# A change to a kernel

A Trainium2 kernel in raw Bass. Each change is traced through the code before it is run; then its result is given, and at the end why.

## The inputs

The reference program's inputs, by name, type and shape:

~~~text
x: float32 [32, 112, 256]
ctx_512: float32 [32, 375, 128]
g_xattn: float32 [1]
g_ffn: float32 [1]
L0_xattn_Wq: float32 [256, 1024]
L0_xattn_Wk: float32 [128, 1024]
L0_xattn_Wv: float32 [128, 1024]
L0_xattn_Wo: float32 [1024, 256]
L0_xattn_bo: float32 [256]
L0_ffn_router_w: float32 [256, 14]
L0_ffn_rms_w: float32 [14, 256]
L0_ffn_w1: float32 [14, 256, 512]
L0_ffn_w2: float32 [14, 512, 256]
L0_ffn_rms_w_s: float32 [2, 256]
L0_ffn_w1_s: float32 [2, 256, 512]
L0_ffn_w2_s: float32 [2, 512, 256]
~~~

## The kernel

This version passes the check below. Parts that the changes do not touch are left out, as marked.

~~~python
from contextlib import ExitStack
import numpy as np
import concourse.bass as bass
from concourse import mybir
ALU = mybir.AluOpType
ACT = mybir.ActivationFunctionType
F32 = mybir.dt.float32
F32R = mybir.dt.float32r
I32 = mybir.dt.int32
U32 = mybir.dt.uint32
AX = mybir.AxisListType.X
P = 128
B, N, D = 32, 112, 256
M, C = 375, 128
MC, MP = 3, 125
MW = M + 1
H, HD = 16, 64
PAIRS = B // 2
HW_ROW = D + 1
E, HID, TOPK, SHARED = 14, 512, 2, 2
TOK = B * N
# ... lines 22 to 29 left out
    eng.nop(nofuse=True)
def fuse_weights(nc, io, sb, banks, ctx):
    if True:
        def sem(name):
            return ctx.enter_context(nc.semaphore(name))
# ... lines 35 to 39 left out
        ident_ok, zeroed = sem("ident_ok"), sem("ident_zeroed")
        turned, turned_dve, turned_act = sem("weights_turned"), sem("turned_dve"), sem("turned_act")
# ... lines 42 to 49 stand in the diff
            sp.dma_start(wq[:], io["Wq"].rearrange("(k p) n -> p k n", p=P)).then_inc(w_in[1], 16)
            sp.dma_start(wv[:], io["Wv"]).then_inc(w_in[2], 16)
# ... lines 52 to 54 left out
            sp.dma_start(sb["bo"][:], io["bo"].partition_broadcast(N)).then_inc(bias_in, 16)
        def gpsimd(pool):
            nc.gpsimd.memset(sb["ident"][:], 0.0).then_inc(zeroed, 1)
# ... lines 58 to 68 stand in the diff
            pool.wait_ge(pad_ok, 4)
        def gpsimd_bias(pool):
            pool.wait_ge(bias_in, 16)
            pool.wait_ge(tanh_ok, 1)
            nc.gpsimd.tensor_scalar(sb["bo"][:], sb["bo"][:], sb["tanh_g"][0:N, 0:1], None, ALU.mult).then_inc(bias_ok, 1)
            pool.wait_ge(bias_ok, 1)
# ... lines 75 to 88 left out
                    last = nc.tensor.transpose(banks[i][:, j * P:(j + 1) * P], src, sb["ident"][:])
# ... lines 90 to 112 left out
        def scalar(act):
# ... lines 114 to 120 left out
            for i in range(16):
                act.wait_ge(fused, i + 1)
                scale = HD ** -0.5 if i < 8 else sb["tanh_g"][:, 0:1]
# ... lines 124 to 129 left out
        def vector(dve):
            dve.wait_ge(tanh_ok, 1)
            for i in range(16):
                dve.wait_ge(fused_hi, i + 1)
                scale = HD ** -0.5 if i < 8 else sb["tanh_g"][:, 0:1]
# ... lines 135 to 140 left out
    for at, parts in ((0, 2), (2 * HID, 4)):
# ... lines 142 to 144 left out
def attend(nc, io, sb, banks):
    with ExitStack() as ctx:
        def buf(name, shape, dt=F32):
            return ctx.enter_context(nc.sbuf_tensor(name, shape, dt))
        def sem(name):
            return ctx.enter_context(nc.semaphore(name))
# ... lines 151 to 163 left out
        for name, shape in (("wk", [P, H * HD]), ("wq", [P, 2, H * HD]), ("wv", [P, H * HD]), ("wo", [P, 8, D]),
                            ("wkT", [P, 8, P]), ("wqT", [P, 8, 2, P]), ("wvT", [P, 8, P])):
# ... lines 166 to 179 left out
        we_in = buf("we_in", [P, WSIZE])
        we = buf("we_split", [P, 2 * WSIZE], F32R)
# ... lines 182 to 188 stand in the diff
        h_stored = [sem(f"h_stored{b}") for b in range(2)]
        res_ready, kv_hi_ready, kv_lo_ready = sem("res_ready"), sem("kv_hi_ready"), sem("kv_lo_ready")
# ... lines 191 to 205 left out
        ident = sb["ident"]
# ... lines 207 to 234 left out
        block = ctx.enter_context(nc.Block())
# ... lines 236 to 241 left out
        def _(sp):
# ... lines 243 to 274 left out
            def store(bi, b):
                sp.wait_ge(h_ready, 2 * bi + 2)
                apart(sp)
                sp.dma_start(io["x2_rows"][bass.ds(bi * N, N)], x2[:, b, :]).then_inc(x_stored[b], 16)
                sp.dma_start(io["h_rows"][bass.ds(bi * N, N)], hrow[:, b, :]).then_inc(h_stored[b], 16)
# ... lines 280 to 282 left out
            for k in range(2):
                sp.dma_start(rms_all[:, :, k], io["rms_w"][:, k * P:(k + 1) * P].rearrange("e p -> p e"),
                             allow_slow_non_contiguous=True).then_inc(rms_landed, 16)
# ... lines 286 to 295 stand in the diff
                if not last:
# ... lines 297 to 307 left out
                if not first and not last:
# ... lines 309 to 325 stand in the diff
        @block.gpsimd
# ... lines 327 to 583 left out
        def _(dve):
# ... lines 585 to 610 left out
            def turned(p, s):
                dve.wait_ge(pT_hi, steps(p, s) + 1)
                at = (s // 4) % 2, slice(None), slice((s % 4) * N, (s % 4 + 1) * N)
# ... lines 614 to 699 left out
            ln2_stats(last, 1)
# ... lines 701 to 717 stand in the diff
def by_group(rows, g):
    return rows[4 * P * g:4 * P * (g + 1)].rearrange("(p t) d -> p t d", t=4)
def shared_hidden(nc, sb, g, e, j, bank):
    for n, (k, (w, h)) in enumerate((k, q) for k in range(2) for q in PRODUCTS):
        last = nc.tensor.matmul(bank[:, :], sb["w1s_" + w][:, e, k, j * P:(j + 1) * P], hT_of(sb, h, g)[:, k, :],
                                start=n == 0, stop=n == 5)
# ... lines 724 to 726 left out
        last = nc.tensor.matmul(bank[:, (t % 2) * D:(t % 2 + 1) * D], hid[h][:, e, j, t * P:(t + 1) * P],
                                sb["w2s_" + w][:, e, j, :], start=n == 0, stop=n == 11)
    return last
def front(nc, io, sb, banks, ctx):
    if True:
        def buf(name, shape, dt=F32):
            return ctx.enter_context(nc.sbuf_tensor("front_" + name, shape, dt))
        def sem(name):
            sb["sem_" + name] = ctx.enter_context(nc.semaphore("front_" + name))
            return sb["sem_" + name]
        h_in = [sb[f"h_in{g}"] for g in range(GROUPS)]
        w1_in, w2_in = sb["w1_in"], sb["w2_in"]
# ... lines 739 to 742 left out
        both, pos, scan = tie, prob, [logit, scan1]
        code_i = buf("code_i", [P, E], I32)
        code = buf("code", [P, E])
        rowmax = buf("rowmax", [P, TILES])
        rowsum = buf("rowsum", [P, TILES])
# ... lines 748 to 767 stand in the diff
        rw_landed, rw_hi, rw_lo = sem("rw_landed"), sem("rw_hi"), sem("rw_lo")
# ... lines 769 to 782 stand in the diff
        def sync(sp):
            def load_h(g):
                sp.dma_start(h_in[g][:], by_group(io["h_rows"], g)).then_inc(h_landed[g], 16)
            def load_weights(e):
                sp.dma_start(rms_s[:, e, :], io["rms_w_s"][e].rearrange("(k p) -> p k", p=P),
# ... lines 788 to 797 stand in the diff
            load_weights(0)
            for g in range(4, GROUPS):
# ... lines 800 to 817 stand in the diff
        def gpsimd(pool):
            nc.gpsimd.iota(code_i[:], pattern=[[-1, E]], base=E, channel_multiplier=0).then_inc(code_made, 1)
            nc.gpsimd.memset(ones[:], 1.0).then_inc(consts, 1)
            nc.gpsimd.memset(above[:], 1.0).then_inc(consts, 1)
            pool.wait_ge(consts, 2)
            nc.gpsimd.affine_select(out=above[:], in_=above[:], compare_op=ALU.is_ge, fill=0.0, base=-1,
                                    pattern=[[1, P]], channel_multiplier=-1).then_inc(consts, 1)
            nc.gpsimd.memset(smaller[:], 1.0).then_inc(consts, 1)
            pool.wait_ge(consts, 4)
# ... lines 827 to 847 stand in the diff
                if g >= 2:
# ... lines 849 to 888 left out
            def output(i):
                e = items[i][1]
                pe.wait_ge(hid_lo_ok, 4 * i + 4)
                for t in range(4):
                    if i > 0 and t % 2 == 0:
                        pe.wait_ge(acc_done, 4 * (i - 1) + t + 2)
# ... lines 895 to 897 left out
            def count_tokens():
                pe.wait_ge(consts, 3)
                pe.wait_ge(step, 1)
# ... lines 901 to 912 stand in the diff
            pe.wait_ge(acc_done, 4 * len(items))
        def weight_parts():
            for e in range(2):
                for k in range(2):
                    yield e, {q: sb["w1s_" + q][:, e, k, :] for q in ("hi", "lo")}, w1_in[:, e, k, :], rms_s[:, e, k:k + 1]
# ... lines 918 to 940 left out
        def vector(dve):
# ... lines 942 to 984 left out
            def gate_pick(k):
# ... lines 986 to 989 left out
                nc.vector.tensor_tensor(pick[k][:], codes, wide(first_code), ALU.is_equal).then_inc(gate, 1)
                if k == 0:
                    dve.wait_ge(gate, n + 2)
                    nc.vector.scalar_tensor_tensor(out=prob[:], in0=pick[0][:], scalar=-2.0, in1=prob[:], op0=ALU.mult,
                                                   op1=ALU.add).then_inc(gate, 1)
            def gate_weights():
                nc.vector.scalar_tensor_tensor(out=rowsum[:], in0=top[0][:], scalar=TOP_EPS, in1=top[1][:], op0=ALU.add,
                                               op1=ALU.add).then_inc(gate, 1)
# ... lines 998 to 1007 stand in the diff
                dve.wait_ge(consts, 6)
                nc.vector.tensor_copy(tile_f[:], tile_i[:]).then_inc(step, 1)
                nc.vector.memset(scan[0][:, 0:1, :], 0.0).then_inc(step, 1)
            def plan_count():
                dve.wait_ge(counted, 2)
                total = COUNT_BANK[1][:, 0:TILES * E].rearrange("p (t e) -> p t e", e=E)
                nc.vector.tensor_copy(scan[0][:, 1:TILES, :], total[:, 0:TILES - 1, :]).then_inc(step, 1)
# ... lines 1015 to 1046 left out
            def plan_slots():
                n = 24
                dve.wait_ge(step, n)
                for k in range(TOPK):
# ... lines 1051 to 1059 stand in the diff
                                        offset[0:1, :].unsqueeze(1).to_broadcast([1, SLOT_TILES, E]), ALU.is_ge
                                        ).then_inc(step, 1)
                nc.vector.tensor_scalar(free_f[:], offset[0:1, :], 1.0, None, ALU.add).then_inc(step, 1)
                dve.wait_ge(step, 29)
                nc.vector.tensor_reduce(owner[:], begun[:], AX, ALU.add).then_inc(step, 1)
# ... lines 1065 to 1096 left out
            def accumulate(i, t):
                g, e = items[i]
                if e == 0 and t == 0 and g in (0, 2):
                    dve.wait_ge(acc_landed[g > 1], 16 * (5 if g else 2))
                dve.wait_ge(o_done, 2 * i + t // 2 + 1)
                if e:
                    dve.wait_ge(acc_done, 4 * i + t - 3)
                out = O_BANK[t // 2][:, (t % 2) * D:(t % 2 + 1) * D]
                nc.vector.tensor_tensor(acc[:, 4 * g + t, :], out, acc[:, 4 * g + t, :], ALU.add).then_inc(acc_done, 1)
# ... lines 1106 to 1143 left out
            for t in range(4):
                accumulate(2, t)
            plan_owner()
            for i in range(4, len(items)):
                for j in range(4):
# ... lines 1149 to 1154 stand in the diff
        return {"sync": sync, "gpsimd": gpsimd, "tensor": tensor, "scalar": scalar, "vector": vector}
def load_experts(sp, io, sb, experts):
    for e in experts:
        sp.dma_start(sb["weights"][:, e % RING, :].bitcast(F32), io["w_split"][e]).then_inc(sb["w_landed"][e % RING], 16)
def routed_experts(nc, io, sb, banks, ctx):
    if True:
        def sem(name):
# ... lines 1162 to 1188 stand in the diff
            for e in range(RING):
                sp.wait_ge(sb["w_landed"][e % RING], 16 * (e // RING) + 16)
                sp.nop(nofuse=True).then_inc(w_ready, 1)
            for e in range(RING, E):
                gone = sp.value_load(free_at[0:1, e - RING + 1:e - RING + 2], min_val=1, max_val=SLOT_TILES + 1)
                sp.wait_ge(o_done, gone)
                apart(sp)
                load_experts(sp, io, sb, [e])
# ... lines 1197 to 1214 stand in the diff
            for k in range(2):
                last = nc.tensor.transpose(HT_BANK[b][:, k * P:(k + 1) * P], h_in[:, t % HB, k * P:(k + 1) * P],
                                           sb["ident"][:])
            last.then_inc(h_turned, 1)
        def tensor(pe):
# ... lines 1220 to 1233 left out
                    last = nc.tensor.transpose(T_BANK[b][:, j * P:(j + 1) * P], hs[:, b, j * P:(j + 1) * P], sb["ident"][:])
                last.then_inc(hid_turned, 1)
            def output(t, slot):
# ... lines 1237 to 1240 left out
                for j in range(4):
                    at = 4 * HID + 2 * j * D
                    nc.tensor.matmul(O_BANK[b][:, :], hidT["hi"][:, b, j, :], part(slot, at, 2 * D), start=j == 0,
                                     stop=j == 3, skip_group_check=True)
                for j in range(4):
                    at = 4 * HID + 2 * j * D
# ... lines 1247 to 1250 left out
            slots = {}
# ... lines 1252 to 1261 left out
        def scalar(act):
# ... lines 1263 to 1268 left out
            def silu(t):
# ... lines 1270 to 1273 left out
                nc.scalar.activation(hs[:, b, :], H_BANK[b][:, :], ACT.Silu).then_inc(silu_ready, 1)
            def hidden_hi(t):
# ... lines 1276 to 1278 left out
                    act.wait_ge(o_done, t)
                nc.scalar.copy(hidT["hi"][:, b, :, :], T_BANK[b][:, :].rearrange("p (j n) -> p j n", j=4)).then_inc(hidT_hi, 1)
# ... lines 1281 to 1290 stand in the diff
                    silu(t)
                if t + 1 < SLOT_TILES:
                    rows_hi(t + 1)
                if 1 <= t <= SLOT_TILES:
# ... lines 1295 to 1304 stand in the diff
            dve.wait_ge(w_ready, e + 1)
# ... lines 1306 to 1308 left out
        def vector(dve):
            def hidden_lo(t):
                b = t % 2
                dve.wait_ge(hidT_hi, t + 1)
                nc.vector.tensor_tensor(hidT["lo"][:, b, :, :], T_BANK[b][:, :].rearrange("p (j n) -> p j n", j=4),
# ... lines 1314 to 1322 stand in the diff
                if 1 <= t <= SLOT_TILES:
# ... lines 1324 to 1329 left out
def shared_after(nc, io, sb, banks, ctx):
    if True:
        def sem(name):
            return ctx.enter_context(nc.semaphore("after_" + name))
        hs, hid = sb["silu"], {q: sb["hid_" + q] for q in ("hi", "lo")}
        acc, y_all = sb["acc"], sb["y_all"]
        y_landed = [sem(f"y_landed{g}") for g in range(GROUPS)]
        y_added, out_stored = sem("y_added"), sem("out_stored")
        h_done, silu_done, hid_hi_ok, hid_lo_ok = sem("h_done"), sem("silu_done"), sem("hid_hi"), sem("hid_lo")
# ... lines 1339 to 1369 stand in the diff
                pe.wait_ge(hid_lo_ok, 4 * i + 4)
                if i >= 2:
                    pe.wait_ge(acc_done, 4 * (i - 2) + 4)
                for t in range(4):
                    last = shared_output(nc, sb, hid, e, t, O_BANK[2 * e + t // 2])
# ... lines 1375 to 1384 left out
        def scalar(act):
            for i, (g, e) in enumerate(items):
                for j in range(4):
# ... lines 1388 to 1390 left out
                    nc.scalar.activation(hs[:, j % 2, :], H_BANK[j][:, :], ACT.Silu).then_inc(silu_done, 1)
# ... lines 1392 to 1394 left out
                    nc.scalar.copy(hid["hi"][:, e, j, :], hs[:, j % 2, :]).then_inc(hid_hi_ok, 1)
# ... lines 1396 to 1409 stand in the diff
                for j in range(4):
# ... lines 1411 to 1418 stand in the diff
    with ExitStack() as ctx:
        sb["w_landed"] = [ctx.enter_context(nc.semaphore(f"place{i}_landed")) for i in range(RING)]
        def over(place, size, buffers):
            at = 0
            for name, shape, dt in buffers:
                sb[name] = nc.alloc_sbuf_tensor_at("over_" + name, shape, dt, offset=place + 4 * at)
                at += -(-int(np.prod(shape[1:])) // 8) * 8
            assert at <= size, (at, size)
# ... lines 1427 to 1446 stand in the diff
        second = routed_experts(nc, io, sb, banks, ctx)
        third = shared_after(nc, io, sb, banks, ctx)
        block = ctx.enter_context(nc.Block())
        @block.sync
# ... lines 1451 to 1465 left out
        @block.vector
        def _(dve):
# ... lines 1468 to 1474 stand in the diff
def build(nc, io):
    scratch(nc, io)
    with ExitStack() as ctx:
        def keep(name, shape, dt=F32):
            return ctx.enter_context(nc.sbuf_tensor("keep_" + name, shape, dt))
        sb = {n: keep(n, s, dt) for n, s, dt in KEPT}
        banks = [ctx.enter_context(nc.psum_tensor(f"bank{i}", [P, 512], F32)) for i in range(8)]
        with ExitStack() as ctx2:
# ... lines 1483 to 1485 left out
            attend(nc, io, sb, banks)
        for n, s, dt in MIX_BUFS:
# ... lines 1488 to 1504 stand in the diff
            ("w2s_hi", [P, SHARED, 4, D], F32R), ("w2s_lo", [P, SHARED, 4, D], F32R)]
# ... lines 1506 to 1513 left out
    arrays, io = {}, {}
# ... lines 1515 to 1517 left out
        io[short] = nc.dram_tensor("in_" + short, a.shape, mybir.dt.from_np(a.dtype), kind="ExternalInput").ap()
# ... lines 1519 to 1522 left out
~~~

## The check

Each version is built for the chip and then run in the instruction-level simulator with its race detector on. The run must end, and the outputs must be finite and agree with the reference within bounds. A version can fail by a data race, a semaphore race, a deadlock, NaN or inf, wrong values, a read of memory that it has not written, or a refusal by the build. The simulator fills memory that was never written with NaN and refuses most reads of bytes that still belong to an earlier tile. The race detector takes semaphore waits and drains, with what follows from them, as order. Queue order serves between TensorE's matmuls and transposes, except in the row-tile case below; on another engine it does not order a compute instruction's write after an earlier compute instruction's read, whatever the distance. It also counts as data races, when nothing orders them, two engines on one PSUM bank and 32-partition quadrant, reads included; two matmuls from different row tiles of one tiling mode into one bank and quadrant; and two Pool instructions in which different Q7 cores both read or both write the same 16 partitions, the cores being counted from each operand's start partition. A wait on an engine's compute instruction covers its earlier compute instructions. Most reads of SBUF or PSUM bytes last written under another tensor's name are refused, padding included.

## Change 1, to the kernel above

~~~diff
--- before.py
+++ after.py
@@ -42,8 +42,7 @@
         fused, fused_hi, fused_lo = sem("fused"), sem("fused_hi"), sem("fused_lo")
         sb["fused_lo"] = fused_lo
         tanh_ok, pad_ok = sem("tanh_ok"), sem("pad_ok")
-        bias_in, bias_ok, fill_ok = sem("bias_in"), sem("bias_ok"), sem("fill_ok")
-        sb["zeroed"], sb["fill_ok"] = zeroed, fill_ok
+        bias_in, bias_ok = sem("bias_in"), sem("bias_ok")
         groups = [(4 * i + par, 4 * i + par + 2) for i in range(4) for par in (0, 1)]
         def sync(sp):
             sp.dma_start(wk[:], io["Wk"]).then_inc(w_in[0], 16)
@@ -58,11 +57,6 @@
             pool.wait_ge(zeroed, 1)
             nc.gpsimd.affine_select(out=sb["ident"][:], in_=sb["ident"][:], compare_op=ALU.not_equal, fill=1.0,
                                     base=0, pattern=[[-1, P]], channel_multiplier=1).then_inc(ident_ok, 1)
-            nc.gpsimd.memset(sb["fill"][:], 0.0).then_inc(zeroed, 1)
-            nc.gpsimd.iota(sb["spare"][:], pattern=[[P, SLOT_TILES]], base=TOPK * TOK, channel_multiplier=1
-                           ).then_inc(fill_ok, 1)
-            pool.wait_ge(zeroed, 2)
-            pool.wait_ge(fill_ok, 1)
             for part in ("kvT_hi", "kvT_lo"):
                 for b in range(2):
                     nc.gpsimd.memset(sb[part][:, b, M:MW].bitcast(F32), 0.0).then_inc(pad_ok, 1)
@@ -182,7 +176,7 @@
         rms_e = buf("rms_e", [P, 2])
         rms_all = buf("rms_all", [P, E, 2])
         hrow = buf("hrow", [N, 2, HW_ROW])
-        x_landed, slots_filled = sem("x_landed"), sem("slots_filled")
+        x_landed = sem("x_landed")
         res_landed = [sem(f"res_landed{b}") for b in range(2)]
         kv_landed = [sem(f"kv_landed{b}") for b in range(2)]
         x_stored = [sem(f"x_stored{b}") for b in range(2)]
@@ -286,10 +280,6 @@
             load_kv(0, 1)
             load_res(0, 0)
             load_res(0, 1)
-            sp.wait_ge(sb["zeroed"], 2)
-            sp.wait_ge(sb["fill_ok"], 1)
-            empty = sb["fill"][:].unsqueeze(1).to_broadcast([P, SLOT_TILES, ROW])
-            sp.dma_start(io["sorted"].rearrange("(t p) d -> p t d", p=P), empty).then_inc(slots_filled, 16)
             load_x(1)
             def body(p, jobs):
                 first, last = isinstance(p, int) and p == 0, XT not in jobs
@@ -309,17 +299,12 @@
                     store_expert(p - 1)
                 store(2 * p, 0)
             body(0, FULL)
-            sp.wait_ge(slots_filled, 16)
-            spare_rows = io["sorted"].rearrange("(t p) d -> p t d", p=P)[:, :, D:D + 1]
-            sp.dma_start(spare_rows, sb["spare"][:].bitcast(F32).unsqueeze(2), allow_slow_non_contiguous=True
-                         ).then_inc(slots_filled, 16)
             with sp.Fori(1, PAIRS - 2) as p:
                 body(p, FULL)
             body(PAIRS - 2, FULL)
             body(PAIRS - 1, LAST)
             store(B - 1, 1)
             sp.wait_ge(we_stored, 16 * E)
-            sp.wait_ge(slots_filled, 32)
             for b in range(2):
                 sp.wait_ge(x_stored[b], 16 * PAIRS)
                 sp.wait_ge(h_stored[b], 16 * PAIRS)
@@ -701,17 +686,20 @@
             ln2_aggregate(last, 1)
             ln2_apply(last, 1)
 SHARED_BUFS = [("ident", [P, P], F32), ("tanh_g", [P, 2], F32), ("bo", [N, D], F32),
-               ("spare", [P, (TOK * TOPK + E * (P - 1)) // P], I32), ("kvT_hi", [P, 2, MW], F32R), ("kvT_lo", [P, 2, MW], F32R),
+               ("kvT_hi", [P, 2, MW], F32R), ("kvT_lo", [P, 2, MW], F32R),
                ("wqk_hi", [P, H, 2 * C], F32R), ("wqk_lo", [P, H, 2 * C], F32R),
                ("wvo_hi", [P, H, D], F32R), ("wvo_lo", [P, H, D], F32R)]
 TILES = TOK // P
 GROUPS = TILES // 4
 SLOT_TILES = (TOK * TOPK + E * (P - 1)) // P
-ROW = D + 2
 WSIZE = 2 * HID + 4 * D
 RING = 5
 BEFORE = 5
 COUNT_AFTER = 1
+COLS = TOPK * TILES
+CHUNK = 8
+CHUNKS = COLS // CHUNK
+CHUNKS_IN = {4: (0, 1), 5: (2, 3), 6: (4, 5), 7: (6,)}
 PRODUCTS = [("hi", "hi"), ("lo", "hi"), ("hi", "lo")]
 def hT_of(sb, q, g):
     return sb[f"hT_{q}{g}"]
@@ -748,20 +736,24 @@
         top = [buf(f"top{k}", [P, TILES]) for k in range(TOPK)]
         first_code = buf("first_code", [P, TILES])
         pick = [sb[f"pick{k}"] for k in range(TOPK)]
-        meta = buf("meta", [P, TILES, TOPK, 2])
+        weight_of = sb["weight_of"]
         ones, above, smaller, weighed = sb["ones"], sb["above"], sb["smaller"], sb["weighed"]
         count = buf("count", [P, E])
         count_i = buf("count_i", [P, E], I32)
         tiles = buf("tiles", [P, E])
         offset = buf("offset", [P, E])
-        slot_f = buf("slot_f", [P, TILES, TOPK])
-        slot = buf("slot", [P, TILES, TOPK], U32)
+        slot_f, slot_i = sb["slot_f"], sb["slot_i"]
+        tile_no, lane_no = sb["tile_no"], sb["lane_no"]
+        count_up_i, count_up = sb["count_up_i"], sb["count_up"]
+        place_i, place = [sb["place_i0"], sb["place_i1"]], [sb["place0"], sb["place1"]]
+        pad_i, pad_row = sb["pad_i"], sb["pad_row"]
+        block_f, from_f, to_f = sb["block_f"], sb["from_f"], sb["to_f"]
+        lane_hot, tile_hot, placed = sb["lane_hot"], sb["tile_hot"], sb["placed"]
         tile_i = sb["tile_i"]
         tile_f, begun, owner, round_ = sb["tile_f"], sb["begun"], sb["owner"], [sb["round0"], sb["round1"]]
         free_f = buf("free_f", [1, E])
         hs, hid = sb["silu"], {q: sb["hid_" + q] for q in ("hi", "lo")}
-        acc, rows = sb["acc"], sb["rows"]
-        RB = 4
+        acc = sb["acc"]
         h_landed = [sem(f"h_landed{g}") for g in range(GROUPS)]
         w_landed, rms_landed = [sem(f"ws_landed{e}") for e in range(SHARED)], sem("rms_landed")
         w_hi, w_lo = sem("ws_hi"), sem("ws_lo")
@@ -769,14 +761,14 @@
         turned, hT_hi, hT_lo = sem("turned"), sem("hT_hi"), sem("hT_lo")
         lt_done, lt_copied, l_turned, l_ready = sem("lt_done"), sem("lt_copied"), sem("l_turned"), sem("l_ready")
         code_made, gate, exp_done = sem("code_made"), sem("gate"), sem("exp_done")
-        consts, step, counted, meta_ok, slot_ok = sem("consts"), sem("step"), sem("counted"), sem("meta_ok"), sem("slot_ok")
+        consts, step, counted, weight_ok = sem("consts"), sem("step"), sem("counted"), sem("weight_ok")
+        nums_i, nums_ok = sem("nums_i"), sem("nums_ok")
+        lanes, tile_eq, hot_ok, hot_used = sem("lanes"), sem("tile_eq"), sem("hot_ok"), sem("hot_used")
+        decoded, rows_of_ok = sem("decoded"), sem("rows_of_ok")
         acc_landed = [sem(f"acc_landed{i}") for i in range(2)]
-        rows_landed = [sem(f"rows_landed{b}") for b in range(RB)]
-        rows_sent = [sem(f"rows_sent{b}") for b in range(RB)]
-        meta_set = sem("meta_set")
         h_done, silu_done, hid_hi_ok, hid_lo_ok = sem("h_done"), sem("silu_done"), sem("hid_hi"), sem("hid_lo")
         o_done, acc_done = sem("o_done"), sem("acc_done")
-        H_BANK, O_BANK, COUNT_BANK = banks[0:4], banks[4:6], banks[6:8]
+        H_BANK, O_BANK, COUNT_BANK, PLACE_BANK = banks[0:4], banks[4:6], banks[6:8], banks[7]
         TURN_BANK, LT_BANK, L_BANK = banks[0:4], banks[4:6], banks[6:8]
         items = [(g, e) for g in range(BEFORE) for e in range(SHARED)]
         GATE_END, PLAN_END = 19, 39
@@ -788,10 +780,6 @@
                              allow_slow_non_contiguous=True).then_inc(rms_landed, 16)
                 sp.dma_start(w1_in[:, e], io["w1_s"][e].rearrange("(k p) n -> p k n", p=P)).then_inc(w_landed[e], 16)
                 sp.dma_start(w2_in[:, e], io["w2_s"][e].rearrange("(j p) n -> p j n", p=P)).then_inc(w_landed[e], 16)
-            def load_rows(u):
-                two = by_group(io["h_rows"], u // 2)[:, 2 * (u % 2):2 * (u % 2) + 2, 0:D]
-                for k in range(TOPK):
-                    sp.dma_start(rows[:, u % RB, :, k, 0:D], two).then_inc(rows_landed[u % RB], 16)
             sp.dma_start(rw[:], io["router_w"].rearrange("(k p) e -> p k e", p=P)).then_inc(rw_landed, 16)
             for g in range(4):
                 load_h(g)
@@ -800,18 +788,12 @@
                 load_h(g)
             load_weights(1)
             sp.wait_ge(l_ready, GROUPS)
-            for g in range(BEFORE):
+            for g in range(GROUPS):
                 sp.dma_start(acc[:, 4 * g:4 * g + 4, :], by_group(io["x2_rows"], g)).then_inc(acc_landed[g > 1], 16)
-            sp.wait_ge(w_lo, 6)
-            for u in range(RB):
-                load_rows(u)
-            for g in range(BEFORE, GROUPS):
-                sp.dma_start(acc[:, 4 * g:4 * g + 4, :], by_group(io["x2_rows"], g)).then_inc(acc_landed[1], 16)
             sp.wait_ge(step, PLAN_END)
+            sp.wait_ge(nums_ok, 4)
+            sp.wait_ge(lanes, 4)
             load_experts(sp, io, sb, [0])
-            for u in range(RB, 2 * GROUPS):
-                sp.wait_ge(rows_sent[u % RB], 64 * (u // RB))
-                load_rows(u)
             for e in (1, 2):
                 sp.wait_ge(h_done, 16 * e)
                 load_experts(sp, io, sb, [e])
@@ -827,21 +809,16 @@
             nc.gpsimd.affine_select(out=smaller[:], in_=smaller[:], compare_op=ALU.is_ge, fill=0.0, base=-1,
                                     pattern=[[1, E], [-1, E]], channel_multiplier=0).then_inc(consts, 1)
             nc.gpsimd.iota(tile_i[:], pattern=[[1, SLOT_TILES]], base=0, channel_multiplier=0).then_inc(consts, 1)
-            for k in range(TOPK):
-                nc.gpsimd.iota(meta[:, :, k, 0].bitcast(I32), pattern=[[4 * P, GROUPS], [1, 4]], base=k * TOK,
-                               channel_multiplier=4).then_inc(meta_ok, 1)
-            pool.wait_ge(meta_ok, 2 + TOPK)
-            pool.wait_ge(slot_ok, 1)
-            for u in range(2 * GROUPS):
-                b = u % RB
-                pool.wait_ge(rows_landed[b], 32 * (u // RB) + 32)
-                nc.gpsimd.tensor_copy(rows[:, b, :, :, D:ROW], meta[:, 2 * u:2 * u + 2, :, :]).then_inc(meta_set, 1)
-                pool.wait_ge(meta_set, u + 1)
-                for t in range(2):
-                    for k in range(TOPK):
-                        at = slot[:, 2 * u + t, k:k + 1]
-                        nc.gpsimd.indirect_dma_start(io["sorted"], bass.IndirectOffsetOnAxis(ap=at, axis=0),
-                                                     rows[:, b, t, k, :], None).then_inc(rows_sent[b], 16)
+            nc.gpsimd.iota(count_up_i[:], pattern=[[1, P]], base=0, channel_multiplier=0).then_inc(nums_i, 1)
+            nc.gpsimd.iota(place_i[0][:].rearrange("p (g t) -> p g t", t=4), pattern=[[0, TOPK * GROUPS], [1, 4]], base=0,
+                           channel_multiplier=4).then_inc(nums_i, 1)
+            nc.gpsimd.iota(place_i[1][:].rearrange("p (g t) -> p g t", t=4), pattern=[[1, TOPK * GROUPS], [0, 4]], base=1,
+                           channel_multiplier=0).then_inc(nums_i, 1)
+            nc.gpsimd.iota(pad_i[:], pattern=[[P, SLOT_TILES]], base=TOPK * TOK, channel_multiplier=1).then_inc(nums_i, 1)
+            pool.wait_ge(nums_i, 4)
+            for made, whole in ((count_up, count_up_i), (place[0], place_i[0]), (place[1], place_i[1]), (pad_row, pad_i)):
+                nc.gpsimd.tensor_copy(made[:], whole[:]).then_inc(nums_ok, 1)
+            pool.wait_ge(nums_ok, 4)
         def tensor(pe):
             def turn(g):
                 pe.wait_ge(h_landed[g], 16)
@@ -901,12 +878,22 @@
                 for lhs, bank in ((above, COUNT_BANK[0]), (ones, COUNT_BANK[1])):
                     nc.tensor.matmul(bank[:, 0:TILES * E], lhs[:], both[:].rearrange("p t e -> p (t e)"), start=True,
                                      stop=True).then_inc(counted, 1)
+            def place_rows(c):
+                pe.wait_ge(hot_ok, 3 * c + 3)
+                for m in range(CHUNK):
+                    last = nc.tensor.matmul(PLACE_BANK[:, 0:2 * SLOT_TILES], lane_hot[:, c % 2, m, :],
+                                            tile_hot[:, c % 2, m, :, :].rearrange("p n t -> p (n t)"),
+                                            start=c == 0 and m == 0, stop=c == CHUNKS - 1 and m == CHUNK - 1,
+                                            skip_group_check=True)
+                last.then_inc(hot_used, 1)
             for i in range(len(items)):
                 hidden(i)
                 if i > 0:
                     output(i - 1)
                 if i == COUNT_AFTER:
                     count_tokens()
+                for c in CHUNKS_IN.get(i - 1, ()):
+                    place_rows(c)
             pe.wait_ge(silu_done, 4 * len(items))
             sb["turn_first_rows"](pe)
             output(len(items) - 1)
@@ -998,10 +985,9 @@
                 dve.wait_ge(gate, 18)
                 nc.vector.reciprocal(rowsum[:], rowsum[:]).then_inc(gate, 1)
                 dve.wait_ge(gate, GATE_END)
-                dve.wait_ge(meta_ok, 2)
                 for k in range(TOPK):
-                    nc.vector.scalar_tensor_tensor(out=meta[:, :, k, 1], in0=top[k][:], scalar=sb["tanh_g"][:, 1:2],
-                                                   in1=rowsum[:], op0=ALU.mult, op1=ALU.mult).then_inc(meta_ok, 1)
+                    nc.vector.scalar_tensor_tensor(out=weight_of[:, k, :], in0=top[k][:], scalar=sb["tanh_g"][:, 1:2],
+                                                   in1=rowsum[:], op0=ALU.mult, op1=ALU.mult).then_inc(weight_ok, 1)
             def plan_both():
                 dve.wait_ge(gate, 17)
                 nc.vector.tensor_tensor(both[:], pick[0][:], pick[1][:], ALU.add).then_inc(step, 1)
@@ -1051,9 +1037,55 @@
                     nc.vector.tensor_tensor(scan[k][:], pos[:], pick[k][:], ALU.mult).then_inc(step, 1)
                 for k in range(TOPK):
                     dve.wait_ge(step, n + 1 + k)
-                    nc.vector.tensor_reduce(slot_f[:, :, k], scan[k][:], AX, ALU.add).then_inc(step, 1)
+                    nc.vector.tensor_reduce(slot_f[:, k, :], scan[k][:], AX, ALU.add).then_inc(step, 1)
                 dve.wait_ge(step, n + 4)
-                nc.vector.tensor_copy(slot[:], slot_f[:]).then_inc(slot_ok, 1)
+                slots = slot_f[:].rearrange("p k t -> p (k t)")
+                nc.vector.tensor_copy(slot_i[:], slots).then_inc(lanes, 1)
+                dve.wait_ge(lanes, 1)
+                nc.vector.tensor_scalar(slot_i[:], slot_i[:], 7, None, ALU.arith_shift_right).then_inc(lanes, 1)
+                dve.wait_ge(lanes, 2)
+                nc.vector.tensor_copy(tile_no[:], slot_i[:]).then_inc(lanes, 1)
+                dve.wait_ge(lanes, 3)
+                nc.vector.scalar_tensor_tensor(out=lane_no[:], in0=tile_no[:], scalar=-float(P), in1=slots, op0=ALU.mult,
+                                               op1=ALU.add).then_inc(lanes, 1)
+            def make_hot(c):
+                b, cols = c % 2, slice(CHUNK * c, CHUNK * c + CHUNK)
+                def each(t, n):
+                    return t[:, cols].unsqueeze(2).to_broadcast([P, CHUNK, n])
+                def up_to(n):
+                    return count_up[:, 0:n].unsqueeze(1).to_broadcast([P, CHUNK, n])
+                if c == 0:
+                    dve.wait_ge(nums_ok, 4)
+                    dve.wait_ge(lanes, 4)
+                if c >= 2:
+                    dve.wait_ge(hot_used, c - 1)
+                if c >= 1:
+                    dve.wait_ge(hot_ok, 3 * c)
+                nc.vector.tensor_tensor(placed[:], up_to(SLOT_TILES), each(tile_no, SLOT_TILES), ALU.is_equal).then_inc(tile_eq, 1)
+                nc.vector.tensor_tensor(lane_hot[:, b, :, :], up_to(P), each(lane_no, P), ALU.is_equal).then_inc(hot_ok, 1)
+                dve.wait_ge(tile_eq, c + 1)
+                for n in range(2):
+                    nc.vector.tensor_tensor(tile_hot[:, b, :, n, :], placed[:], each(place[n], SLOT_TILES), ALU.mult
+                                            ).then_inc(hot_ok, 1)
+            def decode():
+                dve.wait_ge(hot_used, CHUNKS)
+                within, block = PLACE_BANK[:, 0:SLOT_TILES], PLACE_BANK[:, SLOT_TILES:2 * SLOT_TILES]
+                nc.vector.tensor_copy(block_f[:], block).then_inc(decoded, 1)
+                dve.wait_ge(decoded, 1)
+                nc.vector.scalar_tensor_tensor(out=to_f[:], in0=block_f[:], scalar=float(4 * P), in1=within, op0=ALU.mult,
+                                               op1=ALU.add).then_inc(decoded, 1)
+                nc.vector.tensor_scalar(from_f[:], block_f[:], GROUPS + 1.0, -float(TOK), ALU.is_ge, ALU.mult).then_inc(decoded, 1)
+                nc.vector.scalar_tensor_tensor(out=pad_row[:], in0=block_f[:], scalar=0.0, in1=pad_row[:], op0=ALU.is_equal,
+                                               op1=ALU.mult).then_inc(decoded, 1)
+                dve.wait_ge(decoded, 2)
+                nc.vector.tensor_scalar(to_f[:], to_f[:], -float(4 * P), 0.0, ALU.add, ALU.max).then_inc(decoded, 1)
+                dve.wait_ge(decoded, 5)
+                nc.vector.tensor_tensor(from_f[:], from_f[:], to_f[:], ALU.add).then_inc(decoded, 1)
+                nc.vector.tensor_tensor(to_f[:], to_f[:], pad_row[:], ALU.add).then_inc(decoded, 1)
+                dve.wait_ge(decoded, 6)
+                nc.vector.tensor_copy(sb["from_row"][:], from_f[:]).then_inc(rows_of_ok, 1)
+                dve.wait_ge(decoded, 7)
+                nc.vector.tensor_copy(sb["to_row"][:], to_f[:]).then_inc(rows_of_ok, 1)
             def plan_begun():
                 dve.wait_ge(step, 28)
                 nc.vector.tensor_tensor(begun[:], tile_f[:].unsqueeze(2).to_broadcast([1, SLOT_TILES, E]),
@@ -1149,6 +1181,10 @@
                     split_hidden(i, j)
                 for t in range(4):
                     accumulate(i - 1, t)
+                for c in CHUNKS_IN.get(i, ()):
+                    make_hot(c)
+                if i - 1 == max(CHUNKS_IN):
+                    decode()
             sb["split_first_rows"](dve)
             for t in range(4):
                 accumulate(len(items) - 1, t)
@@ -1162,27 +1198,21 @@
             return ctx.enter_context(nc.semaphore("routed_" + name))
         HB, YB = 6, 4
         weights, expert_of, ring_of, free_at = sb["weights"], sb["expert_of"], sb["ring_of"], sb["free_at"]
-        h_in, meta, y = sb["tile_in"], sb["tile_meta"], sb["y"]
+        h_in, y = sb["tile_in"], sb["y"]
         hT = {q: sb["tile_hT_" + q] for q in ("hi", "lo")}
         hidT = {q: sb["hidT_" + q] for q in ("hi", "lo")}
         hs = sb["silu"]
         h_landed = [sem(f"h_landed{b}") for b in range(HB)]
         y_sent = sb["y_sent"] = [sem(f"y_sent{b}") for b in range(YB)]
-        w_ready, meta_ok = sem("w_ready"), sem("meta_ok")
+        w_ready = sem("w_ready")
         h_turned, hT_hi, hT_lo = sem("h_turned"), sem("hT_hi"), sem("hT_lo")
         hid_done, silu_ready, hid_turned = sem("hid_done"), sem("silu_ready"), sem("hid_turned")
         hidT_hi, hidT_lo = sem("hidT_hi"), sem("hidT_lo")
         o_done, y_half, y_ready = sem("o_done"), sem("y_half"), sem("y_ready")
         HT_BANK, H_BANK, T_BANK, O_BANK = banks[0:2], banks[2:4], banks[4:6], banks[6:8]
-        rows = io["sorted"].rearrange("(t p) d -> p t d", p=P)
-        def load_rows(eng, t):
-            eng.dma_start(h_in[:, t % HB, :], rows[:, t, :]).then_inc(h_landed[t % HB], 16)
         def sync(sp):
-            for b in range(4):
-                sp.wait_ge(sb[f"sem_rows_sent{b}"], 64 * len(range(b, 2 * GROUPS, 4)))
-            for t in range(HB):
-                load_rows(sp, t)
             sp.wait_ge(sb["sem_h_done"], 8 * BEFORE)
+            sp.wait_ge(sb["sem_rows_of_ok"], 2)
             load_experts(sp, io, sb, [3])
             sp.wait_ge(sb["sem_o_done"], 4 * BEFORE)
             load_experts(sp, io, sb, [4])
@@ -1197,18 +1227,22 @@
                 sp.wait_ge(sb["w_landed"][e % RING], 16 * (e // RING) + 16)
                 sp.nop(nofuse=True).then_inc(w_ready, 1)
         def gpsimd(pool):
-            def take_meta(t):
-                pool.wait_ge(h_landed[t % HB], 16 * (t // HB) + 16)
-                nc.gpsimd.tensor_copy(meta[:, t, :], h_in[:, t % HB, D:ROW]).then_inc(meta_ok, 1)
-            for t in range(2):
-                take_meta(t)
+            def fetch(t):
+                if t >= HB:
+                    pool.wait_ge(h_turned, t - HB + 1)
+                at = sb["from_row"][:, t:t + 1]
+                nc.gpsimd.indirect_dma_start(h_in[:, t % HB, :], None, io["h_rows"], bass.IndirectOffsetOnAxis(ap=at, axis=0)
+                                             ).then_inc(h_landed[t % HB], 16)
+            pool.wait_ge(sb["sem_rows_of_ok"], 2)
+            for t in range(HB):
+                fetch(t)
             for t in range(SLOT_TILES):
-                if t + 2 < SLOT_TILES:
-                    take_meta(t + 2)
                 pool.wait_ge(y_ready, t + 1)
-                at = meta[:, t, 0:1].bitcast(U32)
+                at = sb["to_row"][:, t:t + 1]
                 nc.gpsimd.indirect_dma_start(io["y_rows"], bass.IndirectOffsetOnAxis(ap=at, axis=0), y[:, t % YB, :], None
                                              ).then_inc(y_sent[t % YB], 16)
+                if t + HB < SLOT_TILES:
+                    fetch(t + HB)
         def turn_rows(pe, t):
             b = t % 2
             pe.wait_ge(h_landed[t % HB], 16 * (t // HB) + 16)
@@ -1281,10 +1315,9 @@
             def first_half(t):
                 b = t % 2
                 act.wait_ge(o_done, t + 2)
-                act.wait_ge(meta_ok, t + 1)
                 if t >= YB:
                     act.wait_ge(y_sent[(t - YB) % YB], 16 * ((t - YB) // YB) + 16)
-                nc.scalar.activation(y[:, t % YB, :], O_BANK[b][:, 0:D], ACT.Copy, scale=meta[:, t, 1:2]).then_inc(y_half, 1)
+                nc.scalar.copy(y[:, t % YB, :], O_BANK[b][:, 0:D]).then_inc(y_half, 1)
             rows_hi(0)
             for t in range(SLOT_TILES + 2):
                 if t < SLOT_TILES:
@@ -1295,10 +1328,6 @@
                     hidden_hi(t - 1)
                 if t >= 2:
                     first_half(t - 2)
-                if 0 <= t - 1 and t - 1 + HB < SLOT_TILES:
-                    act.wait_ge(h_turned, t)
-                    act.wait_ge(meta_ok, t)
-                    load_rows(act, t - 1 + HB)
         def rows_lo(dve, t):
             b = t % 2
             e = dve.value_load(expert_of[0:1, t:t + 1], min_val=0, max_val=E - 1)
@@ -1314,9 +1343,8 @@
                                         hidT["hi"][:, b, :, :].bitcast(F32), ALU.subtract).then_inc(hidT_lo, 1)
             def second_half(t):
                 dve.wait_ge(y_half, t + 1)
-                nc.vector.scalar_tensor_tensor(out=y[:, t % YB, :], in0=O_BANK[t % 2][:, D:2 * D],
-                                               scalar=meta[:, t, 1:2], in1=y[:, t % YB, :], op0=ALU.mult,
-                                               op1=ALU.add).then_inc(y_ready, 1)
+                nc.vector.tensor_tensor(y[:, t % YB, :], O_BANK[t % 2][:, D:2 * D], y[:, t % YB, :], ALU.add
+                                        ).then_inc(y_ready, 1)
             for t in range(SLOT_TILES + 2):
                 if t + 1 < SLOT_TILES:
                     rows_lo(dve, t + 1)
@@ -1339,31 +1367,25 @@
         o_done, acc_done = sem("o_done"), sem("acc_done")
         H_BANK, O_BANK = banks[0:4], banks[4:8]
         items = [(g, e) for g in range(BEFORE, GROUPS) for e in range(SHARED)]
-        order = list(range(BEFORE, GROUPS)) + list(range(BEFORE))
+        Y_IN = {1: (0, 1), 2: (2, 3), 3: (4, 5, 6)}
         def sync(sp):
             def store(g):
                 sp.dma_start(by_group(io["out"], g), acc[:, 4 * g:4 * g + 4, :]).then_inc(out_stored, 16)
             for b, sent in enumerate(sb["y_sent"]):
                 sp.wait_ge(sent, 16 * len(range(b, SLOT_TILES, len(sb["y_sent"]))))
-            for g in order:
+            for g in range(GROUPS):
                 for k in range(TOPK):
                     sp.dma_start(y_all[:, k, 4 * g:4 * g + 4, :], by_group(io["y_rows"][k * TOK:(k + 1) * TOK], g)
                                  ).then_inc(y_landed[g], 16)
             for g in range(BEFORE):
-                sp.wait_ge(y_added, TOPK * (order.index(g) + 1))
+                sp.wait_ge(y_added, 4 * TOPK * (g + 1))
                 store(g)
             for g in range(BEFORE, GROUPS):
                 sp.wait_ge(acc_done, 8 * (g - BEFORE) + 8)
                 store(g)
             sp.wait_ge(out_stored, 16 * GROUPS)
         def gpsimd(pool):
-            for n, g in enumerate(order):
-                pool.wait_ge(y_landed[g], 32)
-                whole = acc[:, 4 * g:4 * g + 4, :]
-                for k in range(TOPK):
-                    if k:
-                        pool.wait_ge(y_added, TOPK * n + k)
-                    nc.gpsimd.tensor_tensor(whole, whole, y_all[:, k, 4 * g:4 * g + 4, :], ALU.add).then_inc(y_added, 1)
+            pool.wait_ge(y_added, 4 * TOPK * GROUPS)
         def tensor(pe):
             def output(i):
                 e = items[i][1]
@@ -1396,14 +1418,24 @@
         def vector(dve):
             def accumulate(i):
                 g, e = items[i]
-                if e == 0:
-                    dve.wait_ge(y_added, TOPK * (g - BEFORE + 1))
                 for t in range(4):
                     dve.wait_ge(o_done, 2 * i + t // 2 + 1)
                     if e:
                         dve.wait_ge(acc_done, 4 * i + t - 3)
+                        dve.wait_ge(y_added, 4 * TOPK * g + 4 + t + 1)
                     out = O_BANK[2 * e + t // 2][:, (t % 2) * D:(t % 2 + 1) * D]
                     nc.vector.tensor_tensor(acc[:, 4 * g + t, :], out, acc[:, 4 * g + t, :], ALU.add).then_inc(acc_done, 1)
+            def add_routed(g):
+                dve.wait_ge(y_landed[g], 32)
+                if g >= BEFORE:
+                    dve.wait_ge(acc_done, 8 * (g - BEFORE) + 4)
+                for k in range(TOPK):
+                    for t in range(4 * g, 4 * g + 4):
+                        if k:
+                            dve.wait_ge(y_added, 4 * TOPK * g + t - 4 * g + 1)
+                        nc.vector.scalar_tensor_tensor(out=acc[:, t, :], in0=y_all[:, k, t, :],
+                                                       scalar=sb["weight_of"][:, k, t:t + 1], in1=acc[:, t, :],
+                                                       op0=ALU.mult, op1=ALU.add).then_inc(y_added, 1)
             for i, (g, e) in enumerate(items):
                 if i >= 2:
                     accumulate(i - 2)
@@ -1411,8 +1443,11 @@
                     dve.wait_ge(hid_hi_ok, 4 * i + j + 1)
                     nc.vector.tensor_tensor(hid["lo"][:, e, j, :], hs[:, j % 2, :],
                                             hid["hi"][:, e, j, :].bitcast(F32), ALU.subtract).then_inc(hid_lo_ok, 1)
-            for i in (len(items) - 2, len(items) - 1):
-                accumulate(i)
+                if i + 1 == len(items):
+                    accumulate(i - 1)
+                for n in Y_IN.get(i, ()):
+                    add_routed(n)
+            accumulate(len(items) - 1)
             dve.wait_ge(acc_done, 4 * len(items))
         return {"sync": sync, "gpsimd": gpsimd, "tensor": tensor, "scalar": scalar, "vector": vector}
 def mix(nc, io, sb, banks):
@@ -1427,20 +1462,28 @@
         ring, slot = sb["weights_at"], 2 * WSIZE
         over(ring, slot, [("logitT", [E, 2, 4 * P], F32), ("logit", [P, TILES, E], F32), ("gate_prob", [P, TILES, E], F32),
                           ("tie", [P, TILES, E], F32), ("scan1", [P, TILES, E], F32), ("ones", [P, P], F32),
-                          ("above", [P, P], F32), ("smaller", [P, E, E], F32), ("weighed", [P, E, E], F32)])
+                          ("above", [P, P], F32), ("smaller", [P, E, E], F32), ("weighed", [P, E, E], F32),
+                          ("count_up_i", [P, P], I32), ("place_i0", [P, COLS], I32), ("place_i1", [P, COLS], I32),
+                          ("pad_i", [P, SLOT_TILES], I32), ("slot_f", [P, TOPK, TILES], F32), ("slot_i", [P, COLS], I32)])
         for i in range(2):
             over(ring + 4 * (i + 1) * slot, slot,
                  [(f"hT_{q}{g}", [P, 2, 4 * P], F32R) for g in (2 * i, 2 * i + 1) for q in ("hi", "lo")])
         over(ring + 12 * slot, slot,
              [("hT_hi4", [P, 2, 4 * P], F32R), ("hT_lo4", [P, 2, 4 * P], F32R),
               ("begun", [1, SLOT_TILES, E], F32), ("tile_i", [1, SLOT_TILES], I32), ("tile_f", [1, SLOT_TILES], F32),
-              ("owner", [1, SLOT_TILES], F32), ("round0", [1, SLOT_TILES], F32), ("round1", [1, SLOT_TILES], F32)])
+              ("owner", [1, SLOT_TILES], F32), ("round0", [1, SLOT_TILES], F32), ("round1", [1, SLOT_TILES], F32),
+              ("tile_no", [P, COLS], F32),
+              ("lane_no", [P, COLS], F32), ("place0", [P, COLS], F32), ("place1", [P, COLS], F32), ("count_up", [P, P], F32),
+              ("pad_row", [P, SLOT_TILES], F32), ("block_f", [P, SLOT_TILES], F32), ("from_f", [P, SLOT_TILES], F32),
+              ("to_f", [P, SLOT_TILES], F32)])
         over(ring + 16 * slot, slot, [("hid_hi", [P, 2, 4, 4 * P], F32R)])
         over(ring + 16 * slot, slot, [("h_in6", [P, 4, HW_ROW], F32)])
         over(ring, 4 * slot, [("y_all", [P, TOPK, TILES, D], F32)])
         over(sb["acc_at"], TILES * D, [(f"h_in{g}", [P, 4, HW_ROW], F32) for g in range(6)])
-        over(sb["rows_at"], 8 * TOPK * ROW, [("w1_in", [P, SHARED, 2, HID], F32), ("w2_in", [P, SHARED, 4, D], F32)])
-        over(sb["rows_at"], 8 * TOPK * ROW,
+        over(sb["stage_at"], STAGE, [("w1_in", [P, SHARED, 2, HID], F32), ("w2_in", [P, SHARED, 4, D], F32)])
+        over(sb["stage_at"], STAGE, [("lane_hot", [P, 2, CHUNK, P], F32R), ("tile_hot", [P, 2, CHUNK, 2, SLOT_TILES], F32R),
+                                     ("placed", [P, CHUNK, SLOT_TILES], F32)])
+        over(sb["stage_at"], STAGE,
              [("tile_hT_hi", [P, 2, 2, P], F32R), ("tile_hT_lo", [P, 2, 2, P], F32R), ("hidT_hi", [P, 2, 4, P], F32R),
               ("hidT_lo", [P, 2, 4, P], F32R), ("y", [P, 4, D], F32)])
         first = front(nc, io, sb, banks, ctx)
@@ -1468,7 +1511,7 @@
             for part in (first, second, third):
                 part["vector"](dve)
 def scratch(nc, io):
-    for name, shape in (("x2_rows", (TOK, D)), ("h_rows", (TOK, HW_ROW)), ("sorted", (SLOT_TILES * P, ROW)),
+    for name, shape in (("x2_rows", (TOK, D)), ("h_rows", (TOK, HW_ROW)),
                         ("w_split", (E, P, 2 * WSIZE)), ("y_rows", (TOPK * TOK + SLOT_TILES * P, D))):
         if name not in io:
             io[name] = nc.dram_tensor(name, shape, F32).ap()
@@ -1488,17 +1531,19 @@
             sb[n] = keep(n, s, dt)
             if n == "acc":
                 sb["acc_at"] = nc.sbuf_base - 4 * TILES * D
-            if n == "rows":
-                sb["rows_at"] = nc.sbuf_base - 4 * 8 * TOPK * ROW
+            if n == "stage":
+                sb["stage_at"] = nc.sbuf_base - 4 * STAGE
             if n == "weights":
                 sb["weights_at"] = nc.sbuf_base - 4 * RING * 2 * WSIZE
         mix(nc, io, sb, banks)
-KEPT = [("ident", [P, P], F32), ("tanh_g", [P, 2], F32), ("fill", [P, ROW], F32)]
+KEPT = [("ident", [P, P], F32), ("tanh_g", [P, 2], F32)]
+STAGE = 4816
 MIX_BUFS = [("weights", [P, RING, 2 * WSIZE], F32R), ("acc", [P, TILES, D], F32), ("pick0", [P, TILES, E], F32),
             ("pick1", [P, TILES, E], F32), ("expert_of", [1, SLOT_TILES], I32), ("ring_of", [1, SLOT_TILES], I32),
             ("free_at", [1, E], I32),
-            ("rows", [P, 4, 2, TOPK, ROW], F32), ("silu", [P, 2, HID], F32), ("hid_lo", [P, 2, 4, 4 * P], F32R),
-            ("tile_in", [P, 6, ROW], F32), ("tile_meta", [P, SLOT_TILES, 2], F32),
+            ("from_row", [P, SLOT_TILES], U32), ("to_row", [P, SLOT_TILES], U32), ("weight_of", [P, TOPK, TILES], F32),
+            ("stage", [P, STAGE], F32), ("silu", [P, 2, HID], F32), ("hid_lo", [P, 2, 4, 4 * P], F32R),
+            ("tile_in", [P, 6, HW_ROW], F32),
             ("hT_hi5", [P, 2, 4 * P], F32R), ("hT_lo5", [P, 2, 4 * P], F32R),
             ("hT_hi6", [P, 2, 4 * P], F32R), ("hT_lo6", [P, 2, 4 * P], F32R),
             ("w1s_hi", [P, SHARED, 2, HID], F32R), ("w1s_lo", [P, SHARED, 2, HID], F32R),
~~~

### Trace

1. The diff, hunk by hunk.
- `fuse_weights`, `attend`: `fill`, `spare`, `fill_ok`, `slots_filled` and the fill DMAs of `sorted` go.
- Constants: `COLS`=56, `CHUNK`=8, `CHUNKS`=7, `CHUNKS_IN`; `ROW` goes. TOK=3584, TILES=28, GROUPS=7, SLOT_TILES=8946//128=69.
- `front` buffers and semaphores: `slot_f`, `slot_i`, `tile_no`, `lane_no`, `place*`, `pad_row`, `lane_hot`, `tile_hot`, `placed`; `PLACE_BANK`=bank 7.
- `front` sync: row loads go, all `acc` loads are merged, waits on `nums_ok` and `lanes` are added.
- `front` Pool: four iotas, four copies. TensorE: `place_rows`. VectorE: `weight_of`, lane arithmetic, `make_hot`, `decode`.
- `routed_experts`: `tile_meta` goes, Pool gathers from `h_rows`, and `y` is unweighted.
- `shared_after`: the routed add moves from Pool to VectorE with `Y_IN`, and `y_added` is counted per tile.
- `mix`, `KEPT`, `MIX_BUFS`: new overlays and `stage`, 4816 words.

2. Overlay space. A ring slot is 4096 words. Slot 0: 1024+4*392+256+400=3248, plus 128+56+56+72+56+56=3672. Slot 3: 2048+968+5*72=3376, plus 4*56+128+4*72=4016. Stage: 2048+2208+552=4808 of 4816. All three fit.

3. Does `load_experts([0])` overwrite live slot-0 data? `slot_f` is last read by the `lane_no` instruction, the fourth `lanes`. The integer iotas are read by the copies to `nums_ok` 4. Sync waits for both and for `PLAN_END`. For slot 3, `sp.wait_ge(sb["sem_rows_of_ok"], 2)` follows all of `decode`, and `sem_h_done` 40 covers `hT_*4`.

4. Does removing `sp.wait_ge(w_lo, 6)` expose `w1_in` and `w2_in`? `lane_hot` and `tile_hot` now lie over them and VectorE writes both at i=4. By then the shared items of both experts have run, so both weight splits were needed. VectorE has also waited `acc_done` on its own later instructions (for item 3, t=3, the value 12), and an engine wait covers earlier ones. The split code itself is left out; nothing printed contradicts this.

5. `make_hot` against `place_rows`. Chunk 0: `hot_ok` reaches 3, TensorE waits 3*0+3. Chunk 2 waits `hot_used` 1, given by `place_rows(0)` in TensorE trip 5 after `output(4)`, whose VectorE inputs precede `make_hot(2)`. Chunk 6 waits `hot_used` 5, raised in trip 7. `placed` is rewritten only after `dve.wait_ge(hot_ok, 3 * c)`. Buffers b=c%2 are freed by `hot_used`. The chunk handshake closes without a cycle.

6. Bank 7 previously held the counts. VectorE read them before its `hot_ok` signal, so TensorE's first placement write is ordered. One `start` at c=0,m=0 begins the sum, and the matmuls between chunks use banks 0-5. By the Trainium skill's PSUM page, a start flag clears only the bank containing its output, so the accumulation survives.

7. Values. `place0` is 4p+t, at most 511; `place1` is 1..14. A real token slot decodes to 512*block+within-512. Blocks of 8 or more subtract 3584 for the source row. An empty slot gives max(-512,0)=0 plus its `pad_row` of at least 7168. All within `y_rows`. The row arithmetic is right.

8. `decode` ordering. After `dve.wait_ge(decoded, 1)` come `to_f` (2), `from_f` (3) and `pad_row` (4). `wait_ge(decoded, 2)` orders the in-place `to_f` (5). `wait_ge(decoded, 5)` covers the three inputs. Then come:
`nc.vector.tensor_tensor(from_f[:], from_f[:], to_f[:], ALU.add)`
`nc.vector.tensor_tensor(to_f[:], to_f[:], pad_row[:], ALU.add)`
Is the write of `to_f` ordered after the sixth instruction's read of it? Between them there is no wait; `wait_ge(decoded, 6)` comes only after the seventh. Under the check, VectorE queue order does not order a write after an earlier read. All 69 words on 128 partitions overlap. This is a write-after-read race on every run.

9. Could an earlier wait cover it? No: the last `decoded` wait before the write is for 5, and the read is the sixth increment. No other semaphore is waited on there. `make_hot` has the matching wait for `placed`; `decode` lacks one for `to_f`.

10. Routed fetch. `fetch(0..5)` follow `rows_of_ok` 2. `fetch(t+6)` waits `h_turned` t+1, the transpose that frees the slot, and `y_ready` t+1 comes from work on earlier rows. Rows are 257 words on both sides. Placement matmuls precede `turn_first_rows` on TensorE, so later writes over `lane_hot` are covered through `h_turned`.

11. `shared_after` on VectorE. Items are (5,0),(5,1),(6,0),(6,1). Trip 1 adds groups 0,1 (`y_added` 16). Trip 2 runs `accumulate(0)`, then adds groups 2,3 (`y_added` 32). Trip 3 starts with `accumulate(1)`, g=5, e=1: `dve.wait_ge(y_added, 4 * TOPK * g + 4 + t + 1)` asks for 40+4+0+1=45. Who can supply it? Only `add_routed`, on this same queue, and groups 4,5,6 come at the end of trip 3. Pool now only waits. VectorE stops there for ever: a certain deadlock too.

12. Other end-of-kernel counts: `store(g)` waits 8g+8 and `add_routed(6)` waits `acc_done` 12, given by `accumulate(2)`. Those are consistent, but are reached only past the stall.

13. Weighing. Two faults hold on every schedule: the unordered `to_f` overwrite in `decode`, in the front phase at trip 8, and the self-wait for 45 in the last phase. The run meets the race first, long before the stall. The forecast is a data race, with deadlock as the alternative if the stall is what gets reported.

Verdict before the run: it fails with a data race (chance of passing: 2 in 100).

### Result

The version deadlocked.

~~~text
DeadlockException: Deadlock detected!
simulate(): machine quiescent with 7 timeline(s) still parked — deadlock:
  Core 0: DVE waits for an instruction of its own.
  The program has branches, so an instruction said to be still to come may never run.
  Core 0: DVE is stuck at I-15649 (TensorTensor, kernel.py:1427): after_y_added (Sem239) is 32 and must be >= 45. DVE I-15679 (TensorScalarPtr, kernel.py:1436) would add 1, but comes 15 instructions after this wait, on the same engine; 23 more instructions would add to it.
  Core 0: ACT is stuck at I-13872 (Activation, kernel.py:1413): after_hid_lo (Sem244) is 12 and must be >= 13. DVE I-15663 (TensorTensor, kernel.py:1444) would add 1, but comes 7 instructions after I-15649, where DVE is stuck; 3 more instructions would add to it.
  Core 0: PL is stuck at I-15737 (UnconditionalBranch, just after kernel.py:1242): after_y_added (Sem239) is 32 and must be >= 56. DVE I-15679 (TensorScalarPtr, kernel.py:1436) would add 1, but comes 15 instructions after I-15649, where DVE is stuck; 23 more instructions would add to it.
  Core 0: PE is stuck at I-12658 (EventSemaphore, just before kernel.py:715): after_hid_lo (Sem244) is 12 and must be >= 16. DVE I-15663 (TensorTensor, kernel.py:1444) would add 1, but comes 7 instructions after I-15649, where DVE is stuck; 3 more instructions would add to it.
  ... the rest is left out
~~~

## Trying a fix

Step 11 found this stall: VectorE holds `after_y_added` at 32, wants 45, and its next increment, I-15679, lies behind the wait. `Y_IN` must place group 5 in trip 2. Step 8's separate `to_f` overwrite is unreported but gets its wait for 6 as well.

~~~diff
--- before.py
+++ after.py
@@ -1082,6 +1082,6 @@
                 dve.wait_ge(decoded, 5)
                 nc.vector.tensor_tensor(from_f[:], from_f[:], to_f[:], ALU.add).then_inc(decoded, 1)
+                dve.wait_ge(decoded, 6)
                 nc.vector.tensor_tensor(to_f[:], to_f[:], pad_row[:], ALU.add).then_inc(decoded, 1)
-                dve.wait_ge(decoded, 6)
                 nc.vector.tensor_copy(sb["from_row"][:], from_f[:]).then_inc(rows_of_ok, 1)
                 dve.wait_ge(decoded, 7)
@@ -1368,5 +1368,5 @@
         H_BANK, O_BANK = banks[0:4], banks[4:8]
         items = [(g, e) for g in range(BEFORE, GROUPS) for e in range(SHARED)]
-        Y_IN = {1: (0, 1), 2: (2, 3), 3: (4, 5, 6)}
+        Y_IN = {1: (0, 1), 2: (2, 3, 4, 5), 3: (6,)}
         def sync(sp):
             def store(g):
~~~

Trip 2 runs `accumulate(0)`, giving `acc_done` 4 for `add_routed(5)`, and ends with `y_added` 48, so `accumulate(1)` finds its 45 to 48. In trip 3 `accumulate(2)` gives 12 for group 6, and the last item needs at most 56. Groups keep their order, so the store counts hold. The moved wait orders the `to_f` overwrite and uses no later increment. The remaining risk is a race or wrong value that the deadlock hid. Chance of passing: 83 in 100.

The patched version passed the check.

The pass confirms that `y_added` now reaches 48 before `accumulate(1)` asks for 45 to 48. This cures the stall. "`Y_IN` must" is too strong: `accumulate(1)` could also move behind `add_routed(5)`, provided that it stays ahead of `accumulate(2)`, since the `acc_done` counts rely on that order. No run tested the `decode` hunk alone, so its need is not shown, and the patched version was not run on a chip.

## Why change 1 failed

The rule is in the code and the message: an in-order queue cannot pass a wait that only its own later instructions satisfy. Before the change Pool made the routed adds on its own queue, groups 5 and 6 first, so another engine supplied VectorE's `y_added` wait. The Trainium skill's TensorE page calls the VectorE queue strict FIFO, so a chip would hang too (not run).

The trace in hindsight. Step 13 went wrong. Step 11 had the exact cause, with 45 against 32, yet step 13 ranked step 8's "write-after-read race on every run" above it and said that the run meets the race first.

Step 8 read the lines correctly: no wait stands between the instruction that adds `to_f` into `from_f` and `nc.vector.tensor_tensor(to_f[:], to_f[:], pad_row[:], ALU.add)`. It took for granted that the check would report this pair. The failing run passed `decode` and stopped much later, with the deadlock as its result. The stated detector rule would suggest a report, and no printed line explains the difference. The patched version has the wait, so its pass does not settle whether the check, or a chip, needs it. Step 9's "No" is right about waits.

What the printed code did settle was the stall: its supplier sits behind the waiter on one queue in every schedule, which needs no detector rule. The word sums of step 2 and the counts of steps 5, 11 and 12 recount correctly. Step 12 is wrong that its counts are reached only past the stall: `y_added` stands at 32 there, which already meets the waits of `store(0)` to `store(3)`.

To carry over. When work moves from another engine onto the queue that waits for it, run the trips by hand and compare each wait with the increments already issued there. A self-wait proven by counts needs no detector rule, unlike a suspected race that rests on how a detector treats two neighbours.
